# A change to a kernel

A Trainium2 kernel in raw Bass. Each change is traced through the code before it is run; then its result is given, and at the end why.

## The inputs

The reference program's inputs, by name, type and shape:

~~~text
x: float32 [2, 1024, 256]
ctx_1024: float32 [2, 64, 256]
mask_BxSxS2_ik1: int32 [2, 1024, 64]
L0_xattn_Wq: float32 [256, 256]
L0_xattn_bq: float32 [256]
L0_xattn_Wk: float32 [256, 256]
L0_xattn_bk: float32 [256]
L0_xattn_Wv: float32 [256, 256]
L0_xattn_bv: float32 [256]
L0_xattn_Wo: float32 [256, 256]
L0_xattn_bo: float32 [256]
L0_ffn_P_w: float32 [64, 256]
L0_ffn_U1: float32 [12, 64]
L0_ffn_U2: float32 [12, 64]
L0_ffn_U3: float32 [12, 64]
L0_ffn_W1: float32 [12, 256, 256]
L0_ffn_W2: float32 [12, 256, 256]
L0_ffn_b2: float32 [12, 256]
~~~

## The kernel

This version passes the check below. Parts that the changes do not touch are left out, as marked.

~~~python
from contextlib import ExitStack
import concourse.bass as bass
from concourse import mybir
ALU = mybir.AluOpType
ACT = mybir.ActivationFunctionType
AX_X = mybir.AxisListType.X
F32 = mybir.dt.float32
F32R = mybir.dt.float32r
BF16 = mybir.dt.bfloat16
I32 = mybir.dt.int32
U32 = mybir.dt.uint32
P = 128
MASKED = -2.0 ** 99
LN_EPS = 1e-5
EULER = 2.718281828459045
TOP_K = 3
def xattn_ffn_kernel(nc: bass.Bass, x, mask, ctx_t, wq_t, bq, wk_t, bk, wv_t, bv, wo_t, bo,
                     p_w, u_t, w1_t, w2_t, b2, out):
    BATCH, SEQ, D = x.shape
    KEYS = mask.shape[2]
    HEADS = 16
    DK = D // HEADS
    C = D // P
    TPB = SEQ // P
    T = BATCH * TPB
    EXPERTS = w1_t.shape[1]
    PAIRS = EXPERTS // 2
    ROUTES = 3 * EXPERTS
    HPC = P // DK
    HP = HEADS // 2
    VW = DK + 1
    CHUNKS = 2 * PAIRS
    RING = 3
    SCALE = float(DK) ** -0.5
    assert 2 * KEYS == P and C == 2 and EXPERTS % 2 == 0 and CHUNKS == T - 4
    def later(t, n):
        return not isinstance(t, int) or t >= n
    def slot1(t):
        return 0 if isinstance(t, int) and t == 0 else 2 * t - 1
    def slot2(t):
        return 2 * T - 1 if isinstance(t, int) and t == T - 1 else 2 * t + 2
    HPG = HPC // 2
    HALF = P // 2
    KBD = 7
    V_SET = KBD + 2 * BATCH
    SETUP = V_SET + 2
    ROW = 32
    SUMS = EXPERTS + 1
    BANK = (0, 1, 2, 3, 4, 6)
    ROUTE_Z, ROUTE_TOP, ROUTE_EXP, ROUTE_INDEX, ROUTE_STEPS = 1, 4, 5, 8, 14
    with ExitStack() as ctx:
        def sb(name, shape, dt=F32):
            return ctx.enter_context(nc.sbuf_tensor(name, shape, dt))
        def sem(name):
            return ctx.enter_context(nc.semaphore(name))
        x_all = sb("x_all", [P, T, D])
        mask_all = sb("mask_all", [P, T, KEYS], I32)
# ... lines 58 to 70 left out
        ident = sb("ident", [P, P])
        ones = sb("ones", [P, P])
# ... lines 73 to 75 left out
        minus_half = sb("minus_half", [P, 1])
        eps = sb("eps", [P, 1])
        waited = sb("waited", [P, 1])
        euler = sb("euler", [P, 3 * TOP_K])
        ident_b = sb("ident_b", [P, P], BF16)
        mask_bias = sb("mask_bias", [P, T, KEYS], BF16)
        ctx_dup = sb("ctx_dup", [P, C, BATCH, 2, KEYS])
# ... lines 83 to 112 left out
        xf = sb("xf", [P, D])
        xf_t = sb("xf_t", [P, C, P])
# ... lines 115 to 123 left out
        top_w = sb("top_w", [P, 3, TOP_K])
        at_e = sb("at_e", [P, 3, EXPERTS, TOP_K])
        w_at_e = sb("w_at_e", [P, 3, EXPERTS, TOP_K])
        c_new = sb("c_new", [P, 3, EXPERTS])
        c_cur = sb("c_cur", [P, 3, EXPERTS])
        c3_hlh = sb("c3_hlh", [P, 3, ROW])
        c3_t = sb("c3_t", [3 * ROW, P], F32R)
        sum1 = [sb(f"sum1_{i}", [P, D]) for i in range(2)]
        sum2 = [s_d[:, :, :].rearrange("p h k -> p (h k)")[:, i * D:(i + 1) * D] for i in range(2)]
# ... lines 133 to 136 left out
        banks = ctx.enter_context(nc.psum_tensor("banks", [P, 8, 512], F32))
# ... lines 138 to 143 left out
        ps_q = banks[:, 7, 0:D].rearrange("p (c t) -> p c t", c=C)
        ps_o_last = banks[:, 7, P:P + D]
        ps_g = banks[:, 6, 0:C * ROUTES].rearrange("p (c r) -> p c r", c=C)
        ps_t = banks[:, 5, 0:D].rearrange("p (c t) -> p c t", c=C)
        ps_c3 = banks[0:3 * ROW, 7, 0:P]
        ps_y = banks[:, 7, P:P + D]
        ps_z = banks[:, 7, P + D:P + D + ROUTES]
        def place_high_keys(engine, b, signal):
            engine.tensor_tensor(kbd_hh[:, b, :, :, :, :].rearrange("p c g h k -> p (c g) h k"),
                                 kt_hh[:, :, :, b * KEYS:(b + 1) * KEYS].rearrange("p c g k -> p (c g) k").unsqueeze(2)
                                 .to_broadcast([P, 2 * C, HPG, KEYS]),
                                 head_in[:, :].unsqueeze(1).unsqueeze(3).to_broadcast([P, 2 * C, HPG, KEYS]),
                                 ALU.mult).then_inc(signal, 1)
        def place_low_keys(engine, b, signal):
            engine.tensor_tensor(kbd_l[:, b, :, :, :],
                                 kt_l[:, :, b * KEYS:(b + 1) * KEYS].unsqueeze(2).to_broadcast([P, C, HPC, KEYS]),
                                 head_of[:, :].unsqueeze(1).unsqueeze(3).to_broadcast([P, C, HPC, KEYS]),
                                 ALU.mult).then_inc(signal, 1)
        def mask_keys(engine, b, signal):
            engine.wait_ge(mask_in[b], 16)
            engine.tensor_scalar(mask_bias[:, b * TPB:(b + 1) * TPB, :], mask_all[:, b * TPB:(b + 1) * TPB, :],
                                 0, MASKED, ALU.is_equal, ALU.mult).then_inc(signal, 1)
        def is_last(t):
            return isinstance(t, int) and t == T - 1
        def h_buffers(t):
            return (xf_h, xf_l) if is_last(t) else (h_h, h_l)
        def weights2(t):
            return c_new if is_last(t) else c_cur
        x_in = [sem(f"x_in{i}") for i in range(4)]
        k_in, q_in, v_in, o_in, ffn_in = (sem(n) for n in ("k_in", "q_in", "v_in", "o_in", "ffn_in"))
        mask_in = [sem(f"mask_in{b}") for b in range(BATCH)]
# ... lines 175 to 189 left out
        xt_done, xt_copied = sem("xt_done"), sem("xt_copied")
# ... lines 191 to 202 left out
        bn2_done, stats2_ready = sem("bn2_done"), sem("stats2_ready")
        var2_ready, rstd2_ready = sem("var2_ready"), sem("rstd2_ready")
        xf_ready, xft_done = sem("xf_ready"), sem("xft_done")
        xf_copied, xf_hi, xf_lo = sem("xf_copied"), sem("xf_hi"), sem("xf_lo")
        z_done = sem("z_done")
        route = sem("route")
        e_ready = sem("e_ready")
        c_moved = sem("c_moved")
        c3_hi, c3_lo = sem("c3_hi"), sem("c3_lo")
        c3t_done, c3t_copied = sem("c3t_done"), sem("c3t_copied")
        y_done, y_added = sem("y_done"), sem("y_added")
        pair_done = sem("pair_done")
        acc = sem("acc")
        h_ready, ht_done = sem("h_ready"), sem("ht_done")
        h_hi, h_lo = sem("h_hi"), sem("h_lo")
# ... lines 218 to 225 left out
        def _(sp):
            sp.dma_start(x_all[:, 0:1, :], x_dram[0][:, 0:1, :]).then_inc(x_in[0], 16)
            sp.dma_start(wk_sb[:, :, :], rows(wk_t)).then_inc(k_in, 16)
            sp.dma_start(wq_sb[:, :, :], rows(wq_t)).then_inc(q_in, 16)
            sp.dma_start(x_all[:, 1:2, :], x_dram[0][:, 1:2, :]).then_inc(x_in[1], 16)
            sp.dma_start(mask_all[:, 0:TPB, :], mask_dram[0]).then_inc(mask_in[0], 16)
            sp.dma_start(wv_sb[:, :, :], rows(wv_t)).then_inc(v_in, 16)
            sp.dma_start(bv_sb[:, :], bv.partition_broadcast(P)).then_inc(bv_in, 16)
            sp.dma_start(bo_sb[:, :], bo.partition_broadcast(P)).then_inc(bo_in, 16)
            sp.dma_start(x_all[:, 2:TPB, :], x_dram[0][:, 2:TPB, :]).then_inc(x_in[2], 16)
            sp.dma_start(wo_sb[:, :, :], rows(wo_t)).then_inc(o_in, 16)
            sp.dma_start(pw_sb[:, :], p_w).then_inc(ffn_in, 16)
            sp.dma_start(u_sb[:, :], u_t).then_inc(ffn_in, 16)
            for i in range(3):
                sp.dma_start(b2_sb[i * ROW:i * ROW + EXPERTS, :], b2).then_inc(ffn_in, 16)
            sp.dma_start(mask_all[:, TPB:T, :], mask_dram[1]).then_inc(mask_in[1], 16)
            sp.dma_start(x_all[:, TPB:T, :], x_dram[1]).then_inc(x_in[3], 16)
            for n in range(CHUNKS):
                layer, pair = n // PAIRS, n % PAIRS
                if n >= RING:
                    sp.wait_ge(w_split, n - RING + 1)
                sp.dma_start(stage[:, n % RING, :, :],
                             w_dram[layer][:, :, pair * 2 * D:(pair + 1) * 2 * D]).then_inc(w_in[n % RING], 16)
            def store(b, j, sums):
                sp.wait_ge(acc, sums)
                sp.dma_start(out_dram[:, b, j, :], x_all[:, j + b * TPB, :]).then_inc(stored, 16)
            for b in range(BATCH):
                with sp.Fori(0, TPB if b < BATCH - 1 else TPB - 1) as j:
                    store(b, j, 2 * SUMS * j + (2 * SUMS * b * TPB + 3 * SUMS))
            store(BATCH - 1, TPB - 1, 2 * SUMS * T)
            sp.wait_ge(stored, 16 * T)
        @block.gpsimd
        def _(pool):
# ... lines 259 to 283 left out
            def inverse_deviation(t, stats, var, out_sem):
                pool.wait_ge(stats, t + 1)
                pool.tensor_tensor(var_eps[:, :], mean_var[:, 1:2], eps[:, :], ALU.add).then_inc(var, 1)
                pool.wait_ge(var, t + 1)
                pool.tensor_tensor(rstd[:, :], var_eps[:, :], minus_half[:, :], ALU.pow).then_inc(out_sem, 1)
            def add_output_bias(t):
                pool.wait_ge(xn_ready, t + 1)
                pool.tensor_tensor(x_all[:, t, :], x_all[:, t, :], bo_sb[:, :], ALU.add).then_inc(xb_ready, 1)
            def split_weights(n, slot):
                pool.wait_ge(w_hi, n + 1)
                pool.tensor_tensor(w_l[:, n, :, :], stage[:, slot, :, :], w_h[:, n, :, :].bitcast(F32),
                                   ALU.subtract).then_inc(w_split, 1)
            def attention(t):
                inverse_deviation(t, stats_ready, var_ready, rstd_ready)
                add_output_bias(t - 1)
# ... lines 299 to 319 left out
            for n in range(CHUNKS - RING, CHUNKS):
# ... lines 321 to 325 left out
                split_weights(n, n % RING)
            def exponentials(t):
                pool.wait_ge(route, ROUTE_STEPS * t + ROUTE_EXP)
                pool.tensor_tensor(top_e[:, :], euler[:, :], top_d[:, :, :].rearrange("p r k -> p (r k)"),
                                   ALU.pow).then_inc(e_ready, 1)
            def split_c3(t):
                if is_last(t):
                    pool.wait_ge(route, ROUTE_STEPS * T)
                else:
                    pool.wait_ge(c_moved, t + 1)
                if later(t, 1):
                    pool.wait_ge(c3t_done, t)
                pool.tensor_tensor(c3_hlh[:, 0:3:2, 0:EXPERTS].bitcast(F32R),
                                   weights2(t)[:, 2:3, :].to_broadcast([P, 2, EXPERTS]),
                                   ones[:, 0:2 * EXPERTS].rearrange("p (k e) -> p k e", k=2),
                                   ALU.mult).then_inc(c3_hi, 1)
                pool.wait_ge(c3_hi, t + 1)
                pool.tensor_tensor(c3_hlh[:, 1, 0:EXPERTS], weights2(t)[:, 2, :], c3_hlh[:, 0, 0:EXPERTS],
                                   ALU.subtract).then_inc(c3_lo, 1)
            exponentials(0)
            inverse_deviation(1, stats2_ready, var2_ready, rstd2_ready)
            exponentials(1)
            split_c3(0)
            with pool.Fori(2, T) as t:
                inverse_deviation(t, stats2_ready, var2_ready, rstd2_ready)
                exponentials(t)
                split_c3(t - 1)
            split_c3(T - 1)
        @block.scalar
        def _(act):
            act.dma_start(ctx_sb[:, :, :], rows(ctx_t)).then_inc(ctx_in, 16)
            act.dma_start(bk_sb[:, :], bk).then_inc(ctx_in, 16)
            act.dma_start(bq_sb[:, :], bq).then_inc(bq_in, 16)
            def copy_xt(t):
                act.wait_ge(xt_done, t + 1)
                if later(t, 1):
                    act.wait_ge(q_done, t)
                nc.scalar.activation(xn_t[:, :, :], ps_x, ACT.Copy).then_inc(xt_copied, 1)
            def q_high(t):
                act.wait_ge(q_done, t + 1)
# ... lines 366 to 378 left out
            def exp_scores(t):
                act.wait_ge(s_ready, t + 1)
                if later(t, 1):
                    act.wait_ge(pt_done, 2 * t)
                nc.scalar.activation(prob[:, :, :], s_d[:, :, :], ACT.Exp).then_inc(p_ready, 1)
            def copy_pt(t):
                if later(t, 1):
                    act.wait_ge(pv_done, t)
                for half in range(2):
                    act.wait_ge(pt_done, 2 * t + half + 1)
                    j = half * HP // 2
                    nc.scalar.activation(prob_t[:, j:j + HP // 2, :], ps_pt[:, j:j + HP // 2, :],
                                         ACT.Copy).then_inc(pt_copied, 1)
            def a_high(t):
                act.wait_ge(at_done, t + 1)
                if later(t, 1):
                    act.wait_ge(o_done, t)
                nc.scalar.activation(a_h[:, :, :], ps_a, ACT.Copy).then_inc(a_hi, 1)
            def copy_xf(t):
                act.wait_ge(xft_done, t + 1)
                if later(t, 1):
                    act.wait_ge(z_done, t)
                    act.wait_ge(xf_lo, t)
                nc.scalar.activation(xf_t[:, :, :], ps_t, ACT.Copy).then_inc(xf_copied, 1)
                act.wait_ge(xf_copied, t + 1)
                nc.scalar.activation(xf_h[:, :, :], xf_t[:, :, :], ACT.Copy).then_inc(xf_hi, 1)
            act.wait_ge(consts_set, 8)
            nc.scalar.activation(ident_b[:, :], ident[:, :], ACT.Copy).then_inc(ident_b_set, 1)
            copy_xt(0)
            act.wait_ge(setup_dve, 3)
            for group in range(2):
                for half in range(2):
                    nc.scalar.activation(kt_hh[half * HALF:(half + 1) * HALF, :, group, :].bitcast(F32R),
                                         kt[group * HALF:(group + 1) * HALF, :, :], ACT.Copy).then_inc(kt_hh_set, 1)
            act.wait_ge(bq_in, 16)
            q_high(0)
# ... lines 415 to 429 left out
            def attention(t):
                copy_pt(t)
                a_high(t - 1)
                q_high(t + 2)
                exp_scores(t + 1)
            def split_weights(g, r):
                act.wait_ge(w_in[r], g * 16 + 16)
                nc.scalar.activation(w_h[:, g * RING + r, :, :], stage[:, r, :, :], ACT.Copy).then_inc(w_hi, 1)
# ... lines 438 to 447 left out
                if r < RING - 1:
                    copy_xt(T + 1 - RING + r)
            copy_xf(0)
            copy_pt(T - 2)
            a_high(T - 3)
            exp_scores(T - 1)
            copy_pt(T - 1)
            a_high(T - 2)
            a_high(T - 1)
            copy_xf(1)
            def h_high(t):
                act.wait_ge(ht_done, t + 1)
                nc.scalar.activation(h_buffers(t)[0][:, :, :], ps_t, ACT.Copy).then_inc(h_hi, 1)
            def copy_c3t(t):
                act.wait_ge(c3t_done, t + 1)
                nc.scalar.activation(c3_t[:, :], ps_c3, ACT.Copy).then_inc(c3t_copied, 1)
            def gelu(t, acc_count):
                act.wait_ge(acc, acc_count)
                if later(t, 1):
                    act.wait_ge(ht_done, t)
                nc.scalar.activation(h[:, :], h_in[:, :], ACT.Gelu).then_inc(h_ready, 1)
            gelu(0, SUMS)
            def experts(t):
                h_high(t)
                copy_c3t(t)
                gelu(t + 1, SUMS * 2 * (t + 1))
                copy_xf(t + 2)
            experts(0)
            with act.Fori(1, T - 2) as t:
                experts(t)
            h_high(T - 2)
            copy_c3t(T - 2)
            gelu(T - 1, SUMS * 2 * (T - 1))
            h_high(T - 1)
            copy_c3t(T - 1)
        @block.vector
        def _(dve):
            def statistics(t, src, done, ready):
                dve.bn_stats(bn[:, :], src[:, t, :]).then_inc(done, 1)
                dve.wait_ge(done, t + 1)
                dve.memset(waited[:, :], 0.0)
                dve.bn_aggr(mean_var[:, :], bn[:, :]).then_inc(ready, 1)
            def normalise(t, src, dst, rstd_sem, ready):
                dve.wait_ge(rstd_sem, t + 1)
                dve.tensor_scalar(dst[:, :], src[:, t, :], mean_var[:, 0:1], rstd[:, 0:1],
                                  ALU.subtract, ALU.mult).then_inc(ready, 1)
            def stats1(t):
                statistics(t, x_all, bn_done, stats_ready)
            def normalise1(t):
                if later(t, 1):
                    dve.wait_ge(xt_done, t)
                normalise(t, x_all, xn, rstd_ready, xn_ready)
            def normalise2(t):
                dve.wait_ge(xft_done, t)
                normalise(t, x_all, xf, rstd2_ready, xf_ready)
# ... lines 503 to 512 left out
            def max_scores(t):
                dve.wait_ge(s_done, t + 1)
                dve.tensor_reduce(s_max[:, :], ps_s, AX_X, ALU.max).then_inc(s_maxed, 1)
            def subtract_max(t):
                if later(t, 1):
                    dve.wait_ge(p_ready, t)
                dve.wait_ge(s_maxed, t + 1)
                dve.tensor_tensor(s_d[:, :, :], ps_s, s_max[:, :].unsqueeze(2).to_broadcast([P, HEADS, KEYS]),
                                  ALU.subtract).then_inc(s_ready, 1)
            def divide_by_sum(t):
                dve.wait_ge(pv_done, t + 1)
                pv = ps_v.rearrange("p (h v) -> p h v", v=VW)
                dve.reciprocal(r_sum[:, :], pv[:, :, DK]).then_inc(sum_rec, 1)
                dve.wait_ge(sum_rec, t + 1)
                if later(t, 1):
                    dve.wait_ge(at_done, t)
                dve.tensor_tensor(a_n[:, :].rearrange("p (h v) -> p h v", v=DK), pv[:, :, 0:DK],
                                  r_sum[:, :].unsqueeze(2).to_broadcast([P, HEADS, DK]),
                                  ALU.mult).then_inc(a_ready, 1)
            def a_low(t):
                dve.wait_ge(a_hi, t + 1)
                if later(t, 1):
                    dve.wait_ge(o_done, t)
                dve.tensor_tensor(a_l[:, :, :], ps_a, a_h[:, :, :].bitcast(F32), ALU.subtract).then_inc(a_lo, 1)
            def add_attention(t):
                dve.wait_ge(o_done, t + 1)
                dve.wait_ge(xb_ready, t + 1)
                o = ps_o_last if is_last(t) else ps_o
                dve.tensor_tensor(x_all[:, t, :], o, x_all[:, t, :], ALU.add).then_inc(x2_ready, 1)
# ... lines 542 to 566 left out
            def add_value_bias(b):
                dve.wait_ge(v_done, b + 1)
                for side in range(2):
                    r = slice(side * KEYS, (side + 1) * KEYS)
                    v = banks[r, 2 + b, 0:D].rearrange("p (j s v) -> p j s v", s=2, v=DK)[:, :, side, :]
                    bias = bv_sb[r, :].rearrange("p (j s v) -> p j s v", s=2, v=DK)[:, :, side, :]
                    dve.tensor_tensor(v_ext[r, b, :, side * VW:side * VW + DK], v, bias,
                                      ALU.add).then_inc(setup_dve, 1)
# ... lines 575 to 595 left out
            def attention(t):
                max_scores(t + 1)
                subtract_max(t + 1)
                a_low(t - 1)
                normalise1(t + 3)
                q_low(t + 2)
                divide_by_sum(t)
                add_attention(t - 1)
# ... lines 604 to 611 left out
            def xf_low(t):
                dve.wait_ge(xf_hi, t + 1)
                dve.tensor_tensor(xf_l[:, :, :], xf_t[:, :, :], xf_h[:, :, :].bitcast(F32), ALU.subtract).then_inc(xf_lo, 1)
            def h_low(t):
                dve.wait_ge(h_hi, t + 1)
                high, low = h_buffers(t)
                dve.tensor_tensor(low[:, :, :], ps_t, high[:, :, :].bitcast(F32), ALU.subtract).then_inc(h_lo, 1)
            def find_top(t):
                n = ROUTE_STEPS * t
                dve.wait_ge(z_done, t + 1)
                dve.tensor_copy(z_sb[:, :, :].rearrange("p r e -> p (r e)"), ps_z).then_inc(route, 1)
                dve.wait_ge(route, n + ROUTE_Z)
                dve.memset(waited[:, :], 0.0)
                for r in range(3):
                    dve.max(top[:, r, :], z_sb[:, r, :]).then_inc(route, 1)
                dve.wait_ge(route, n + ROUTE_TOP)
                if later(t, 1):
                    dve.wait_ge(e_ready, t)
                dve.tensor_tensor(top_d[:, :, :], top[:, :, 0:TOP_K],
                                  top[:, :, 0:1].to_broadcast([P, 3, TOP_K]), ALU.subtract).then_inc(route, 1)
                for r in range(3):
                    dve.max_index(top_i[:, r, :], top[:, r, :], z_sb[:, r, :]).then_inc(route, 1)
            def combine_weights(t):
                n = ROUTE_STEPS * t + ROUTE_INDEX
                dve.wait_ge(route, n)
                dve.tensor_tensor(at_e[:, :, :, :],
                                  top_i[:, :, 0:TOP_K].unsqueeze(2).to_broadcast([P, 3, EXPERTS, TOP_K]),
                                  iota_e[:, :].unsqueeze(1).unsqueeze(3).to_broadcast([P, 3, EXPERTS, TOP_K]),
                                  ALU.is_equal).then_inc(route, 1)
                dve.wait_ge(e_ready, t + 1)
                e = top_e[:, :].rearrange("p (r k) -> p r k", r=3)
                dve.tensor_reduce(e_sum[:, :], e, AX_X, ALU.add).then_inc(route, 1)
                dve.wait_ge(route, n + 2)
                dve.reciprocal(e_rec[:, :], e_sum[:, :]).then_inc(route, 1)
                dve.wait_ge(route, n + 3)
                dve.tensor_tensor(top_w[:, :, :], e, e_rec[:, :].unsqueeze(2).to_broadcast([P, 3, TOP_K]),
                                  ALU.mult).then_inc(route, 1)
                dve.wait_ge(route, n + 4)
                dve.tensor_tensor(w_at_e[:, :, :, :], at_e[:, :, :, :],
                                  top_w[:, :, :].unsqueeze(2).to_broadcast([P, 3, EXPERTS, TOP_K]),
                                  ALU.mult).then_inc(route, 1)
                dve.wait_ge(route, n + 5)
                if later(t, 1):
                    dve.wait_ge(c_moved, t)
                dve.tensor_reduce(c_new[:, :, :], w_at_e[:, :, :, :], AX_X, ALU.add).then_inc(route, 1)
            def move_weights(t):
                dve.wait_ge(route, ROUTE_STEPS * (t + 1))
                if later(t, 1):
                    dve.wait_ge(c3t_done, t)
                    dve.wait_ge(acc, SUMS * (2 * t + 1))
                dve.tensor_copy(c_cur[:, :, :], c_new[:, :, :]).then_inc(c_moved, 1)
            def sum_pair(slot, pair, weights, sums, added):
                dve.wait_ge(pair_done, PAIRS * slot + pair + 1)
                for e in (2 * pair, 2 * pair + 1):
                    product = banks[:, BANK[pair], (e % 2) * D:(e % 2 + 1) * D]
                    if pair == 0 and e >= added:
                        dve.tensor_scalar(sums[e % 2][:, :], product, weights[:, e:e + 1], None,
                                          ALU.mult).then_inc(acc, 1)
                        continue
                    if pair > 0:
                        dve.wait_ge(acc, SUMS * slot + e - 1)
                    dve.scalar_tensor_tensor(out=sums[e % 2][:, :], in0=product, scalar=weights[:, e:e + 1],
                                             in1=sums[e % 2][:, :], op0=ALU.mult, op1=ALU.add).then_inc(acc, 1)
            def last_sum(slot, sums, dst):
                dve.wait_ge(acc, SUMS * slot + EXPERTS)
                dve.tensor_tensor(dst, sums[0][:, :], sums[1][:, :], ALU.add).then_inc(acc, 1)
            def layer1_pairs(t, pairs, last=True):
                for pair in pairs:
                    if pair == 0:
                        dve.wait_ge(route, ROUTE_STEPS * (t + 1))
                    if pair == 0 and later(t, 1):
                        dve.wait_ge(h_ready, t)
                    sum_pair(slot1(t), pair, c_new[:, 0, :], sum1, 0)
                    if pair == PAIRS - 1 and last:
                        last_sum(slot1(t), sum1, h_in[:, :])
            def start_layer2(t):
                dve.wait_ge(y_done, t + 1)
                if is_last(t):
                    dve.wait_ge(acc, SUMS * slot2(t))
                dve.tensor_tensor(sum2[0][:, :], ps_y, x_all[:, t, :], ALU.add).then_inc(y_added, 1)
                dve.wait_ge(y_added, t + 1)
                if not is_last(t):
                    dve.wait_ge(c_moved, t + 1)
            def layer2_pairs(t, pairs):
                for pair in pairs:
                    sum_pair(slot2(t), pair, weights2(t)[:, 1, :], sum2, 1)
                    if pair == PAIRS - 1:
                        last_sum(slot2(t), sum2, x_all[:, t, :])
            max_scores(T - 2)
# ... lines 701 to 714 left out
            combine_weights(0)
            normalise2(1)
            layer1_pairs(0, range(0, 2))
            a_low(T - 2)
            divide_by_sum(T - 1)
            add_attention(T - 2)
            layer1_pairs(0, range(2, 3))
            a_low(T - 1)
            layer1_pairs(0, range(3, PAIRS), last=False)
            add_attention(T - 1)
            xf_low(1)
            last_sum(0, sum1, h_in[:, :])
            find_top(1)
            move_weights(0)
            combine_weights(1)
            def experts(t, ahead=True):
                if ahead:
                    statistics(t + 2, x_all, bn2_done, stats2_ready)
                layer1_pairs(t + 1, range(0, 3))
                h_low(t)
                if ahead:
                    normalise2(t + 2)
                layer1_pairs(t + 1, range(3, PAIRS))
                start_layer2(t)
                layer2_pairs(t, range(0, 1))
                if ahead:
                    xf_low(t + 2)
                layer2_pairs(t, range(1, 4))
                if ahead:
                    find_top(t + 2)
                else:
                    h_low(t + 1)
                layer2_pairs(t, range(4, PAIRS))
                if ahead:
                    move_weights(t + 1)
                    combine_weights(t + 2)
            experts(0)
            with dve.Fori(1, T - 2) as t:
                experts(t)
            experts(T - 2, ahead=False)
            start_layer2(T - 1)
            layer2_pairs(T - 1, range(PAIRS))
        @block.tensor
        def _(pe):
            def split_product(dst, left, right):
                (lh, ll), (rh, rl) = left, right
                terms = [(c, a, b) for c in range(C) for a, b in ((lh, rh), (ll, rh), (lh, rl))]
                for i, (c, a, b) in enumerate(terms):
                    ins = pe.matmul(dst, a(c), b(c), start=(i == 0), stop=(i == len(terms) - 1))
                return ins
            def whole(w):
                return lambda c: w[:, c, :]
            def keys_project(m):
                for c in range(C):
                    ins = pe.matmul(banks[:, 0, m * P:(m + 1) * P], wk_sb[:, c, m * P:(m + 1) * P],
                                    ctx_sb[:, c, :], start=(c == 0), stop=(c == C - 1))
                ins.then_inc(kt_done, 1)
            def values_project(b):
                pe.wait_ge(v_in, 16)
                pe.wait_ge(setup_dve, 1)
                for c in range(C):
                    ins = pe.matmul(banks[:, 2 + b, 0:D], ctx_dup[:, c, b, :, :].rearrange("p s k -> p (s k)"),
                                    wv_sb[:, c, :], start=(c == 0), stop=(c == C - 1))
                ins.then_inc(v_done, 1)
            def router_weights():
                pe.wait_ge(ffn_in, 80)
                for c in range(C):
                    ins = pe.matmul(ps_g[:, c, :], pw_sb[:, c * P:(c + 1) * P],
                                    u_sb[:, :], start=True, stop=True)
                ins.then_inc(g_done, 1)
            def transpose_x(t):
                pe.wait_ge(xn_ready, t + 1)
                if later(t, 1):
                    pe.wait_ge(xt_copied, t)
                for c in range(C):
                    ins = pe.transpose(ps_x[:, c, :], xn[:, c * P:(c + 1) * P], ident[:, :])
                ins.then_inc(xt_done, 1)
            def queries(t):
                pe.wait_ge(xt_copied, t + 1)
                if later(t, 1):
                    pe.wait_ge(q_copied, C * t)
                for m in range(C):
                    for c in range(C):
                        ins = pe.matmul(ps_q[:, m, :], wq_sb[:, c, m * P:(m + 1) * P], xn_t[:, c, :],
                                        start=(c == 0), stop=(c == C - 1))
                ins.then_inc(q_done, 1)
# ... lines 801 to 814 left out
            def transpose_probs(t):
                pe.wait_ge(p_ready, t + 1)
                if later(t, 1):
                    pe.wait_ge(pt_copied, 2 * t)
                for half in range(2):
                    for j in range(half * HP // 2, (half + 1) * HP // 2):
                        ins = pe.transpose(ps_pt[:, j, :], prob[:, 2 * j:2 * j + 2, :].rearrange("p h k -> p (h k)"),
                                           ident[:, :])
                    ins.then_inc(pt_done, 1)
            def weigh_values(t, b):
                if later(t, 1):
                    pe.wait_ge(a_ready, t)
                for half in range(2):
                    pe.wait_ge(pt_copied, 2 * t + half + 1)
                    for j in range(half * HP // 2, (half + 1) * HP // 2):
                        ins = pe.matmul(ps_v[:, j * 2 * VW:(j + 1) * 2 * VW], prob_t[:, j, :], v_ext[:, b, j, :],
                                        start=True, stop=True)
                ins.then_inc(pv_done, 1)
            def transpose_a(t):
                pe.wait_ge(a_ready, t + 1)
                if later(t, 1):
                    pe.wait_ge(x2_ready, t)
                else:
                    pe.wait_ge(setup_dve, V_SET + 1)
                for c in range(C):
                    ins = pe.transpose(ps_a[:, c, :], a_n[:, c * P:(c + 1) * P], ident[:, :])
                ins.then_inc(at_done, 1)
            def output_project(t):
                if isinstance(t, int) and t == 0:
                    pe.wait_ge(wo_lo, 1)
                pe.wait_ge(a_lo, t + 1)
                o = ps_o_last if is_last(t) else ps_o
                split_product(o, (whole(a_h), whole(a_l)), (whole(wo_h), whole(wo_l))).then_inc(o_done, 1)
            def transpose_xf(t):
                pe.wait_ge(xf_ready, t + 1)
                if later(t, 2):
                    pe.wait_ge(h_lo, t - 1)
                else:
                    pe.wait_ge(xf_copied if t else xt_copied, 1 if t else T)
                for c in range(C):
                    ins = pe.transpose(ps_t[:, c, :], xf[:, c * P:(c + 1) * P], ident[:, :])
                ins.then_inc(xft_done, 1)
            def logits(t):
                pe.wait_ge(xf_copied, t + 1)
                if later(t, 2):
                    pe.wait_ge(y_added, t - 1)
                elif t == 1:
                    pe.wait_ge(x2_ready, T)
                for c in range(C):
                    ins = pe.matmul(ps_z, xf_t[:, c, :], router_w[:, c, :], start=(c == 0), stop=(c == C - 1))
                ins.then_inc(z_done, 1)
            def transpose_h(t):
                pe.wait_ge(h_ready, t + 1)
                n = min(t + 2, T) if isinstance(t, int) else t + 2
                pe.wait_ge(xf_copied, n)
                for c in range(C):
                    ins = pe.transpose(ps_t[:, c, :], h[:, c * P:(c + 1) * P], ident[:, :])
                ins.then_inc(ht_done, 1)
            def transpose_c3(t):
                pe.wait_ge(c3_lo, t + 1)
                if later(t, 1):
                    pe.wait_ge(y_added, t)
                pe.transpose(ps_c3, c3_hlh[:, :, :].rearrange("p k r -> p (k r)"), ident[:, :]).then_inc(c3t_done, 1)
            def expert_bias(t):
                pe.wait_ge(c3t_copied, t + 1)
                pe.matmul(ps_y, c3_t[:, :], b2_hhl[:, :], start=True, stop=True).then_inc(y_done, 1)
            def expert_pairs(slot, pairs, left, layer):
                for pair in pairs:
                    if later(slot, 1):
                        pe.wait_ge(acc, SUMS * slot - SUMS + 2 * pair + 2)
                    n = layer * PAIRS + pair
                    split_product(banks[:, BANK[pair], :], left,
                                  (lambda c: w_h[:, n, c, :], lambda c: w_l[:, n, c, :])).then_inc(pair_done, 1)
# ... lines 888 to 912 left out
            def attention(t, b, b_next):
                scores(t + 1, b_next)
                transpose_probs(t)
                transpose_a(t - 1)
                queries(t + 2)
                weigh_values(t, b)
                output_project(t - 1)
# ... lines 920 to 949 left out
            output_project(T - 1)
            logits(1)
            pe.wait_ge(w_split, CHUNKS)
            def experts(t, ahead=True):
                pe.wait_ge(xf_lo, t + 2)
                expert_pairs(slot1(t + 1), range(0, 3), xf_parts, 0)
                transpose_h(t)
                transpose_c3(t)
                expert_pairs(slot1(t + 1), range(3, PAIRS), xf_parts, 0)
                expert_bias(t)
                pe.wait_ge(h_lo, t + 1)
                if ahead:
                    transpose_xf(t + 2)
                expert_pairs(slot2(t), range(0, 3), h_parts, 1)
                if ahead:
                    logits(t + 2)
                else:
                    transpose_h(t + 1)
                    transpose_c3(t + 1)
                expert_pairs(slot2(t), range(3, PAIRS), h_parts, 1)
            experts(0)
            with pe.Fori(1, T - 2) as t:
                experts(t)
            experts(T - 2, ahead=False)
            expert_bias(T - 1)
            pe.wait_ge(h_lo, T)
            expert_pairs(2 * T - 1, range(PAIRS), [whole(part) for part in h_buffers(T - 1)], 1)
_INS = ["x", "mask", "ctx_t", "wq_t", "bq", "wk_t", "bk", "wv_t", "bv", "wo_t", "bo", "p_w", "u_t", "w1_t", "w2_t", "b2"]
_OUTS = [((2, 1024, 256), "float32")]
def kernel(x, ctx_1024, mask_BxSxS2_ik1, L0_xattn_Wq, L0_xattn_bq, L0_xattn_Wk, L0_xattn_bk, L0_xattn_Wv,
# ... lines 980 to 1001 left out
    for name in _INS:
        a = _np.ascontiguousarray(laid_out[name])
        arrays[f"in_{name}_dram"] = a
        args.append(nc.dram_tensor(f"in_{name}_dram", a.shape, _mybir.dt.from_np(a.dtype), kind="ExternalInput").ap())
    for i, (shape, dtype) in enumerate(_OUTS):
        dt = _mybir.dt.from_np(_np.dtype(dtype))
        args.append(nc.dram_tensor(f"out_{i}_dram", shape, dt, kind="ExternalOutput").ap())
# ... lines 1009 to 1012 left out
~~~

## The check

Each version is built for the chip and then run in the instruction-level simulator with its race detector on. The run must end, and the outputs must be finite and agree with the reference within bounds. A version can fail by a data race, a semaphore race, a deadlock, NaN or inf, wrong values, a read of memory that it has not written, or a refusal by the build. The simulator fills memory that was never written with NaN and refuses most reads of bytes that still belong to an earlier tile.

## Change 1, to the kernel above

~~~diff
--- before.py
+++ after.py
@@ -76,6 +76,7 @@
         minus_half = sb("minus_half", [P, 1])
         eps = sb("eps", [P, 1])
         waited = sb("waited", [P, 1])
+        waited_p = sb("waited_p", [P, 1])
         euler = sb("euler", [P, 3 * TOP_K])
         ident_b = sb("ident_b", [P, P], BF16)
         mask_bias = sb("mask_bias", [P, T, KEYS], BF16)
@@ -124,8 +125,6 @@
         top_w = sb("top_w", [P, 3, TOP_K])
         at_e = sb("at_e", [P, 3, EXPERTS, TOP_K])
         w_at_e = sb("w_at_e", [P, 3, EXPERTS, TOP_K])
-        c_new = sb("c_new", [P, 3, EXPERTS])
-        c_cur = sb("c_cur", [P, 3, EXPERTS])
         c3_hlh = sb("c3_hlh", [P, 3, ROW])
         c3_t = sb("c3_t", [3 * ROW, P], F32R)
         sum1 = [sb(f"sum1_{i}", [P, D]) for i in range(2)]
@@ -144,7 +143,8 @@
         ps_q = banks[:, 7, 0:D].rearrange("p (c t) -> p c t", c=C)
         ps_o_last = banks[:, 7, P:P + D]
         ps_g = banks[:, 6, 0:C * ROUTES].rearrange("p (c r) -> p c r", c=C)
-        ps_t = banks[:, 5, 0:D].rearrange("p (c t) -> p c t", c=C)
+        ps_h = banks[:, 5, 0:D].rearrange("p (c t) -> p c t", c=C)
+        ps_xf = banks[:, 5, D:2 * D].rearrange("p (c t) -> p c t", c=C)
         ps_c3 = banks[0:3 * ROW, 7, 0:P]
         ps_y = banks[:, 7, P:P + D]
         ps_z = banks[:, 7, P + D:P + D + ROUTES]
@@ -167,8 +167,8 @@
             return isinstance(t, int) and t == T - 1
         def h_buffers(t):
             return (xf_h, xf_l) if is_last(t) else (h_h, h_l)
-        def weights2(t):
-            return c_new if is_last(t) else c_cur
+        def combine_row(t, r):
+            return mask_all[:, t, r * EXPERTS:(r + 1) * EXPERTS].bitcast(F32)
         x_in = [sem(f"x_in{i}") for i in range(4)]
         k_in, q_in, v_in, o_in, ffn_in = (sem(n) for n in ("k_in", "q_in", "v_in", "o_in", "ffn_in"))
         mask_in = [sem(f"mask_in{b}") for b in range(BATCH)]
@@ -207,7 +207,6 @@
         z_done = sem("z_done")
         route = sem("route")
         e_ready = sem("e_ready")
-        c_moved = sem("c_moved")
         c3_hi, c3_lo = sem("c3_hi"), sem("c3_lo")
         c3t_done, c3t_copied = sem("c3t_done"), sem("c3t_copied")
         y_done, y_added = sem("y_done"), sem("y_added")
@@ -329,28 +328,32 @@
                 pool.tensor_tensor(top_e[:, :], euler[:, :], top_d[:, :, :].rearrange("p r k -> p (r k)"),
                                    ALU.pow).then_inc(e_ready, 1)
             def split_c3(t):
-                if is_last(t):
-                    pool.wait_ge(route, ROUTE_STEPS * T)
-                else:
-                    pool.wait_ge(c_moved, t + 1)
+                pool.wait_ge(route, ROUTE_STEPS * (t + 1))
                 if later(t, 1):
                     pool.wait_ge(c3t_done, t)
+                pool.tensor_tensor(waited_p[:, :], ones[:, 0:1], ones[:, 0:1], ALU.mult)
                 pool.tensor_tensor(c3_hlh[:, 0:3:2, 0:EXPERTS].bitcast(F32R),
-                                   weights2(t)[:, 2:3, :].to_broadcast([P, 2, EXPERTS]),
+                                   combine_row(t, 2).unsqueeze(1).to_broadcast([P, 2, EXPERTS]),
                                    ones[:, 0:2 * EXPERTS].rearrange("p (k e) -> p k e", k=2),
                                    ALU.mult).then_inc(c3_hi, 1)
                 pool.wait_ge(c3_hi, t + 1)
-                pool.tensor_tensor(c3_hlh[:, 1, 0:EXPERTS], weights2(t)[:, 2, :], c3_hlh[:, 0, 0:EXPERTS],
+                pool.tensor_tensor(waited_p[:, :], ones[:, 0:1], ones[:, 0:1], ALU.mult)
+                pool.tensor_tensor(c3_hlh[:, 1, 0:EXPERTS], combine_row(t, 2), c3_hlh[:, 0, 0:EXPERTS],
                                    ALU.subtract).then_inc(c3_lo, 1)
             exponentials(0)
             inverse_deviation(1, stats2_ready, var2_ready, rstd2_ready)
+            split_c3(0)
+            inverse_deviation(2, stats2_ready, var2_ready, rstd2_ready)
             exponentials(1)
-            split_c3(0)
-            with pool.Fori(2, T) as t:
-                inverse_deviation(t, stats2_ready, var2_ready, rstd2_ready)
+            split_c3(1)
+            inverse_deviation(3, stats2_ready, var2_ready, rstd2_ready)
+            with pool.Fori(2, T - 2) as t:
                 exponentials(t)
-                split_c3(t - 1)
-            split_c3(T - 1)
+                split_c3(t)
+                inverse_deviation(t + 2, stats2_ready, var2_ready, rstd2_ready)
+            for t in range(T - 2, T):
+                exponentials(t)
+                split_c3(t)
         @block.scalar
         def _(act):
             act.dma_start(ctx_sb[:, :, :], rows(ctx_t)).then_inc(ctx_in, 16)
@@ -399,8 +402,13 @@
                 if later(t, 1):
                     act.wait_ge(z_done, t)
                     act.wait_ge(xf_lo, t)
-                nc.scalar.activation(xf_t[:, :, :], ps_t, ACT.Copy).then_inc(xf_copied, 1)
+                if later(t, 3):
+                    act.wait_ge(h_lo, t - 2)
+                nc.scalar.activation(xf_t[:, :, :], ps_xf, ACT.Copy).then_inc(xf_copied, 1)
+            def xf_high(t):
                 act.wait_ge(xf_copied, t + 1)
+                if later(t, 1):
+                    act.wait_ge(pair_done, PAIRS * slot1(t - 1) + PAIRS)
                 nc.scalar.activation(xf_h[:, :, :], xf_t[:, :, :], ACT.Copy).then_inc(xf_hi, 1)
             act.wait_ge(consts_set, 8)
             nc.scalar.activation(ident_b[:, :], ident[:, :], ACT.Copy).then_inc(ident_b_set, 1)
@@ -448,6 +456,7 @@
                 if r < RING - 1:
                     copy_xt(T + 1 - RING + r)
             copy_xf(0)
+            xf_high(0)
             copy_pt(T - 2)
             a_high(T - 3)
             exp_scores(T - 1)
@@ -455,11 +464,16 @@
             a_high(T - 2)
             a_high(T - 1)
             copy_xf(1)
+            xf_high(1)
             def h_high(t):
                 act.wait_ge(ht_done, t + 1)
-                nc.scalar.activation(h_buffers(t)[0][:, :, :], ps_t, ACT.Copy).then_inc(h_hi, 1)
+                if later(T - 4, t):
+                    act.wait_ge(xft_done, t + 4)
+                nc.scalar.activation(h_buffers(t)[0][:, :, :], ps_h, ACT.Copy).then_inc(h_hi, 1)
             def copy_c3t(t):
                 act.wait_ge(c3t_done, t + 1)
+                if later(T - 2, t):
+                    act.wait_ge(route, ROUTE_STEPS * (t + 1) + ROUTE_Z)
                 nc.scalar.activation(c3_t[:, :], ps_c3, ACT.Copy).then_inc(c3t_copied, 1)
             def gelu(t, acc_count):
                 act.wait_ge(acc, acc_count)
@@ -467,19 +481,24 @@
                     act.wait_ge(ht_done, t)
                 nc.scalar.activation(h[:, :], h_in[:, :], ACT.Gelu).then_inc(h_ready, 1)
             gelu(0, SUMS)
-            def experts(t):
+            act.wait_ge(c3t_done, 1)
+            act.wait_ge(route, ROUTE_STEPS + ROUTE_Z)
+            nc.scalar.activation(c3_t[:, :], ps_c3, ACT.Copy).then_inc(c3t_copied, 1)
+            copy_xf(2)
+            def experts(t, left):
                 h_high(t)
-                copy_c3t(t)
+                copy_c3t(t + 1)
+                if left > 2:
+                    xf_high(t + 2)
                 gelu(t + 1, SUMS * 2 * (t + 1))
-                copy_xf(t + 2)
-            experts(0)
-            with act.Fori(1, T - 2) as t:
-                experts(t)
-            h_high(T - 2)
-            copy_c3t(T - 2)
-            gelu(T - 1, SUMS * 2 * (T - 1))
+                if left > 3:
+                    copy_xf(t + 3)
+            experts(0, T)
+            with act.Fori(1, T - 3) as t:
+                experts(t, T)
+            experts(T - 3, 3)
+            experts(T - 2, 2)
             h_high(T - 1)
-            copy_c3t(T - 1)
         @block.vector
         def _(dve):
             def statistics(t, src, done, ready):
@@ -615,10 +634,12 @@
             def h_low(t):
                 dve.wait_ge(h_hi, t + 1)
                 high, low = h_buffers(t)
-                dve.tensor_tensor(low[:, :, :], ps_t, high[:, :, :].bitcast(F32), ALU.subtract).then_inc(h_lo, 1)
+                dve.tensor_tensor(low[:, :, :], ps_h, high[:, :, :].bitcast(F32), ALU.subtract).then_inc(h_lo, 1)
             def find_top(t):
                 n = ROUTE_STEPS * t
                 dve.wait_ge(z_done, t + 1)
+                if later(t, 1):
+                    dve.wait_ge(c3t_done, t)
                 dve.tensor_copy(z_sb[:, :, :].rearrange("p r e -> p (r e)"), ps_z).then_inc(route, 1)
                 dve.wait_ge(route, n + ROUTE_Z)
                 dve.memset(waited[:, :], 0.0)
@@ -651,15 +672,8 @@
                                   top_w[:, :, :].unsqueeze(2).to_broadcast([P, 3, EXPERTS, TOP_K]),
                                   ALU.mult).then_inc(route, 1)
                 dve.wait_ge(route, n + 5)
-                if later(t, 1):
-                    dve.wait_ge(c_moved, t)
-                dve.tensor_reduce(c_new[:, :, :], w_at_e[:, :, :, :], AX_X, ALU.add).then_inc(route, 1)
-            def move_weights(t):
-                dve.wait_ge(route, ROUTE_STEPS * (t + 1))
-                if later(t, 1):
-                    dve.wait_ge(c3t_done, t)
-                    dve.wait_ge(acc, SUMS * (2 * t + 1))
-                dve.tensor_copy(c_cur[:, :, :], c_new[:, :, :]).then_inc(c_moved, 1)
+                dve.tensor_reduce(mask_all[:, t, 0:ROUTES].bitcast(F32).rearrange("p (r e) -> p r e", r=3),
+                                  w_at_e[:, :, :, :], AX_X, ALU.add).then_inc(route, 1)
             def sum_pair(slot, pair, weights, sums, added):
                 dve.wait_ge(pair_done, PAIRS * slot + pair + 1)
                 for e in (2 * pair, 2 * pair + 1):
@@ -681,20 +695,19 @@
                         dve.wait_ge(route, ROUTE_STEPS * (t + 1))
                     if pair == 0 and later(t, 1):
                         dve.wait_ge(h_ready, t)
-                    sum_pair(slot1(t), pair, c_new[:, 0, :], sum1, 0)
+                    sum_pair(slot1(t), pair, combine_row(t, 0), sum1, 0)
                     if pair == PAIRS - 1 and last:
                         last_sum(slot1(t), sum1, h_in[:, :])
             def start_layer2(t):
                 dve.wait_ge(y_done, t + 1)
+                dve.wait_ge(c3t_copied, t + 1 if is_last(t) else t + 2)
                 if is_last(t):
                     dve.wait_ge(acc, SUMS * slot2(t))
                 dve.tensor_tensor(sum2[0][:, :], ps_y, x_all[:, t, :], ALU.add).then_inc(y_added, 1)
                 dve.wait_ge(y_added, t + 1)
-                if not is_last(t):
-                    dve.wait_ge(c_moved, t + 1)
             def layer2_pairs(t, pairs):
                 for pair in pairs:
-                    sum_pair(slot2(t), pair, weights2(t)[:, 1, :], sum2, 1)
+                    sum_pair(slot2(t), pair, combine_row(t, 1), sum2, 1)
                     if pair == PAIRS - 1:
                         last_sum(slot2(t), sum2, x_all[:, t, :])
             max_scores(T - 2)
@@ -715,6 +728,7 @@
             combine_weights(0)
             normalise2(1)
             layer1_pairs(0, range(0, 2))
+            statistics(2, x_all, bn2_done, stats2_ready)
             a_low(T - 2)
             divide_by_sum(T - 1)
             add_attention(T - 2)
@@ -724,34 +738,37 @@
             add_attention(T - 1)
             xf_low(1)
             last_sum(0, sum1, h_in[:, :])
+            normalise2(2)
             find_top(1)
-            move_weights(0)
+            statistics(3, x_all, bn2_done, stats2_ready)
             combine_weights(1)
-            def experts(t, ahead=True):
-                if ahead:
-                    statistics(t + 2, x_all, bn2_done, stats2_ready)
+            normalise2(3)
+            def experts(t, left):
                 layer1_pairs(t + 1, range(0, 3))
                 h_low(t)
-                if ahead:
-                    normalise2(t + 2)
+                if left > 2:
+                    find_top(t + 2)
+                if left > 4:
+                    statistics(t + 4, x_all, bn2_done, stats2_ready)
                 layer1_pairs(t + 1, range(3, PAIRS))
                 start_layer2(t)
                 layer2_pairs(t, range(0, 1))
-                if ahead:
+                if left > 2:
                     xf_low(t + 2)
-                layer2_pairs(t, range(1, 4))
-                if ahead:
-                    find_top(t + 2)
+                layer2_pairs(t, range(1, 3))
+                if left > 2:
+                    combine_weights(t + 2)
                 else:
                     h_low(t + 1)
-                layer2_pairs(t, range(4, PAIRS))
-                if ahead:
-                    move_weights(t + 1)
-                    combine_weights(t + 2)
-            experts(0)
-            with dve.Fori(1, T - 2) as t:
-                experts(t)
-            experts(T - 2, ahead=False)
+                if left > 4:
+                    normalise2(t + 4)
+                layer2_pairs(t, range(3, PAIRS))
+            experts(0, T)
+            with dve.Fori(1, T - 4) as t:
+                experts(t, T)
+            experts(T - 4, 4)
+            experts(T - 3, 3)
+            experts(T - 2, 2)
             start_layer2(T - 1)
             layer2_pairs(T - 1, range(PAIRS))
         @block.tensor
@@ -847,33 +864,33 @@
                 split_product(o, (whole(a_h), whole(a_l)), (whole(wo_h), whole(wo_l))).then_inc(o_done, 1)
             def transpose_xf(t):
                 pe.wait_ge(xf_ready, t + 1)
-                if later(t, 2):
-                    pe.wait_ge(h_lo, t - 1)
+                if later(t, 1):
+                    pe.wait_ge(xf_copied, t)
                 else:
-                    pe.wait_ge(xf_copied if t else xt_copied, 1 if t else T)
+                    pe.wait_ge(xt_copied, T)
                 for c in range(C):
-                    ins = pe.transpose(ps_t[:, c, :], xf[:, c * P:(c + 1) * P], ident[:, :])
+                    ins = pe.transpose(ps_xf[:, c, :], xf[:, c * P:(c + 1) * P], ident[:, :])
                 ins.then_inc(xft_done, 1)
             def logits(t):
                 pe.wait_ge(xf_copied, t + 1)
-                if later(t, 2):
-                    pe.wait_ge(y_added, t - 1)
+                if later(t, 3):
+                    pe.wait_ge(y_added, t - 2)
                 elif t == 1:
                     pe.wait_ge(x2_ready, T)
+                if later(t, 2):
+                    pe.wait_ge(c3t_copied, t - 1)
                 for c in range(C):
                     ins = pe.matmul(ps_z, xf_t[:, c, :], router_w[:, c, :], start=(c == 0), stop=(c == C - 1))
                 ins.then_inc(z_done, 1)
             def transpose_h(t):
                 pe.wait_ge(h_ready, t + 1)
-                n = min(t + 2, T) if isinstance(t, int) else t + 2
-                pe.wait_ge(xf_copied, n)
+                if later(t, 1):
+                    pe.wait_ge(h_lo, t)
                 for c in range(C):
-                    ins = pe.transpose(ps_t[:, c, :], h[:, c * P:(c + 1) * P], ident[:, :])
+                    ins = pe.transpose(ps_h[:, c, :], h[:, c * P:(c + 1) * P], ident[:, :])
                 ins.then_inc(ht_done, 1)
             def transpose_c3(t):
                 pe.wait_ge(c3_lo, t + 1)
-                if later(t, 1):
-                    pe.wait_ge(y_added, t)
                 pe.transpose(ps_c3, c3_hlh[:, :, :].rearrange("p k r -> p (k r)"), ident[:, :]).then_inc(c3t_done, 1)
             def expert_bias(t):
                 pe.wait_ge(c3t_copied, t + 1)
@@ -950,28 +967,34 @@
             output_project(T - 1)
             logits(1)
             pe.wait_ge(w_split, CHUNKS)
-            def experts(t, ahead=True):
+            transpose_c3(0)
+            transpose_xf(2)
+            def experts(t, left):
                 pe.wait_ge(xf_lo, t + 2)
                 expert_pairs(slot1(t + 1), range(0, 3), xf_parts, 0)
+                pe.wait_ge(xf_copied, min(t + 3, T) if isinstance(t, int) else t + 3)
+                if left > 2:
+                    logits(t + 2)
+                expert_bias(t)
+                transpose_c3(t + 1)
                 transpose_h(t)
-                transpose_c3(t)
+                if left > 3:
+                    transpose_xf(t + 3)
                 expert_pairs(slot1(t + 1), range(3, PAIRS), xf_parts, 0)
-                expert_bias(t)
                 pe.wait_ge(h_lo, t + 1)
-                if ahead:
-                    transpose_xf(t + 2)
-                expert_pairs(slot2(t), range(0, 3), h_parts, 1)
-                if ahead:
-                    logits(t + 2)
+                if left > 2:
+                    expert_pairs(slot2(t), range(PAIRS), h_parts, 1)
                 else:
+                    expert_pairs(slot2(t), range(0, 3), h_parts, 1)
+                    pe.wait_ge(y_added, t + 1)
+                    expert_bias(t + 1)
                     transpose_h(t + 1)
-                    transpose_c3(t + 1)
-                expert_pairs(slot2(t), range(3, PAIRS), h_parts, 1)
-            experts(0)
-            with pe.Fori(1, T - 2) as t:
-                experts(t)
-            experts(T - 2, ahead=False)
-            expert_bias(T - 1)
+                    expert_pairs(slot2(t), range(3, PAIRS), h_parts, 1)
+            experts(0, T)
+            with pe.Fori(1, T - 3) as t:
+                experts(t, T)
+            experts(T - 3, 3)
+            experts(T - 2, 2)
             pe.wait_ge(h_lo, T)
             expert_pairs(2 * T - 1, range(PAIRS), [whole(part) for part in h_buffers(T - 1)], 1)
 _INS = ["x", "mask", "ctx_t", "wq_t", "bq", "wk_t", "bk", "wv_t", "bv", "wo_t", "bo", "p_w", "u_t", "w1_t", "w2_t", "b2"]
~~~

### Trace

**Step 1. The hunks, in order.**
- `waited_p`, `[P,1]` fp32, is new. `c_new` and `c_cur` go.
- `ps_t` becomes `ps_h` (bank 5, columns 0:256) and `ps_xf` (bank 5, columns 256:512).
- `weights2` becomes `combine_row`, a view into `mask_all[:, t, ...]`. Semaphore `c_moved` goes.
- Pool: `split_c3` waits on `route`, and two `waited_p` writes are added. The calls are reordered.
- Scalar: `copy_xf` and `xf_high` are separated. `h_high`, `copy_c3t` and the schedule change.
- Vector: `find_top` waits for `c3t_done`, the reduce writes `mask_all`, `move_weights` goes, and `start_layer2` waits for `c3t_copied`. Statistics run four tiles ahead.
- Tensor: new waits in `transpose_xf`, `logits` and `transpose_h`. `transpose_c3` loses its `y_added` wait. The loop is reordered.

**Step 2. Sizes and names.** `BANK` has six entries, so PAIRS = 6, EXPERTS = 12, ROUTES = 36 and SUMS = 13. CHUNKS = 12 gives T = 16. KEYS = 64, so 36 words fit in one row of `mask_all`. int32 viewed as fp32 keeps 4-byte alignment. SBUF shrinks slightly. Every printed use of the removed names is replaced.

**Step 3. Are the mask bytes still needed when weights replace them?** `mask_keys` turns `mask_all` into `mask_bias` with a signal. The scores of all tiles derive from that, and the first reduce into `mask_all` follows `max_scores(T - 2)`. The waits that use those signals are partly left out (scores). On the printed lines the mask is consumed during attention. Each tile then has its own row, so no later reduce overwrites a row still being read. That replaces the removed `c_moved` wait before the reduce and the `c3t_done` and `acc` waits of `move_weights`.

**Step 4. Are the weights written before they are read?** `layer1_pairs` waits `route >= 14(t+1)` at pair 0, and `split_c3` waits for the same value. Layer 2 of tile t runs on Vector after that wait. Tile 0 needs 14 and tile 15 needs 224, which is 16 × 14. RAW is closed.

**Step 5. Pool order.** The prologue is exponentials 0, deviation 1, split 0, deviation 2, exponentials 1, split 1, deviation 3. Vector supplies `statistics(2)`, `normalise2(2)`, `find_top(1)`, `statistics(3)`, `combine_weights(1)`, `normalise2(3)`. Deviation 3 sits behind split 1, which needs `route` 28 and `c3t_done` 1. Both come before `normalise2(3)`. The loop t = 2..13 produces deviations 4..15, and splits 14 and 15 follow. `mean_var` and `rstd` alternate strictly between statistics and normalise. Is a repeated `waited_p` write unordered? The second follows the wait on `c3_hi`, and the next tile's follows `c3t_done`, which itself follows `c3_lo`. It is ordered.

**Step 6. Bank 7: z, y and c3 share it, so may two engines meet there?** Tensor in trip t issues `logits(t+2)`, `expert_bias(t)`, `transpose_c3(t+1)`. Readers, in order:
- Vector's `find_top(t+2)` waits `z_done` t+3 and `c3t_done` t+2, so all three writes are over.
- Scalar's `copy_c3t(t+1)` waits `route` 14(t+2)+1, which is the z copy.
- Vector's `start_layer2(t)` waits `c3t_copied` t+2.
- Tensor's next write, `logits(t+3)`, waits `y_added` t+1 and `c3t_copied` t+2.

The Trainium skill's PSUM page says different engines on one bank and quadrant collide even at disjoint columns; this chain separates them.

**Step 7. Bank 7 at the ends.** Start: `logits(1)` follows `x2_ready` 16, then `transpose_c3(0)`. `find_top(1)` waits `c3t_done` 1, and the hand-written copy waits `route` 15. `logits(2)` waits `c3t_copied` 1. End: trip 14 has no logits, so what protects y of tile 13 from `expert_bias(14)`? Slot 29 pair 0 waits `acc` 29·13−13+2 = 366. That needs layer 2 pair 0 of tile 13 (slot 28 starts at 364), and Vector passed `y_added` 14 before it. `expert_bias(14)` waits `c3t_copied` 15. `copy_c3t(15)` omits its route wait, as no tile 16 exists. `start_layer2(14)` waits for copy 16, and `expert_bias(15)` follows `y_added` 15. `start_layer2(15)` waits `c3t_copied` 16.

**Step 8. Bank 5: two halves, three engines.** Tensor writes `transpose_h(t)`, then `transpose_xf(t+3)`. `h_high(t)` waits `xft_done` t+4, so both are done. `h_low(t)` follows `h_hi`. `copy_xf(t+3)` waits `h_lo` t+1. The next `transpose_h(t+1)` waits `h_lo` t+1, and the bare `xf_copied` t+4 wait precedes it. Trip 12 gives `xft_done` 16; trip 13 skips the wait, as there is no transpose 16. Trip 0: `copy_xf(2)` precedes `xf_copied` 3. The attention-phase tenant of the bank is in unprinted lines.

**Step 9. Comparison with a loop variable.** `later(T - 4, t)` and `later(T - 2, t)` evaluate `12 >= t` and `14 >= t` on a register expression inside Fori. A truthy result emits the wait that Step 8 needs; falsehood would expose bank 5, and an exception would stop the build. The Trainium skill does not say which. Every loop value, 1..12, ought to take the wait. The same residual doubt holds for `weights[:, e:e + 1]`, now a pointer scalar at a register-held offset.

**Step 10. Operand buffers.** `xf_high(t+2)` waits `pair_done` 6(2t+1)+6, so layer 1 of tile t+1 has read `xf_h`. `xf_low` follows `xf_hi`, which covers `xf_l` too. `copy_xf(t+3)` waits `z_done` t+3 and `xf_lo` t+3, covering `xf_t`. `h_high(15)` writes `xf_h` after `ht_done` 16, issued after slot 29. The Trainium skill's TensorE page states that MATMULs complete in program order. `c3_t` is rewritten only after `c3t_done` t+2, which follows `expert_bias(t)`.

**Step 11. Is there a cycle?** Trip 0: Tensor needs `xf_copied` 3, which needs `transpose_xf(2)`, `normalise2(2)` and `xf_lo` 2, all in the prologue. `transpose_c3(1)` needs split 1. `transpose_xf(3)` needs `normalise2(3)`. `h_high(0)`, `h_low(0)`, `find_top(2)`, `copy_c3t(1)`, `start_layer2(0)` then run in turn. `xf_high(2)` needs pairs to 12, which Tensor issues after `transpose_xf(3)` without needing `gelu(1)`. Trip 6 shifts the same dependencies: `normalise2(10)` needs `xft_done` 10, from this trip, and deviation 10, behind split 8. Trip 14: `y_added` 15 needs `y_done` 15 and copy 16, both available, and `transpose_h(15)` needs `gelu(15)` at `acc` 390, which slot 29 ends on. No cycle forms.

**Step 12. Weighing.** No printed access lacks an order. The riskiest is bank 5, where the upper half is now written beside `ps_h`; `act.wait_ge(xft_done, t + 4)` closes it, together with `h_lo` in `copy_xf`. What is left is the builder's handling of the symbolic comparison and of the dynamic scalar. The forecast is a pass.

Verdict before the run: it passes the check (chance of passing: 77 in 100).

### Result

The version passed the check. It also gave the right result on a Trainium2 chip.

## Why change 1 passed

A near version failed with a data race:

~~~text
PsumBankConflict: PSUM bank conflict (core 0): DVE READ(banks) and the earlier PE WRITE(banks) both use PSUM bank 7, partitions 0-31, and nothing orders them: the earlier instruction is PE instruction #663 and engine DVE is only synchronized with PE instructions through #662.
Prior Instruction I-2491 :  PE Matmult wait:S[c3_lo]>=1 out=[dt.float32@banks_set+3584:[[4096, 96], [1, 128]]] in=[dt.float32@ident_set:[[128, 128], [1, 128]], dt.float32@c3_hlh_set:[[96, 128], [1, 96]]] start_tensor_calc=True stop_tensor_calc=True is_transpose=True tile_size=(128, 128) tile_position=(0, 0)  update:S[c3t_done]++1
[cut]
~~~

From that version to this one:

~~~diff
--- before.py
+++ after.py
@@ -77,4 +77,5 @@
         eps = sb("eps", [P, 1])
         waited = sb("waited", [P, 1])
+        waited_p = sb("waited_p", [P, 1])
         euler = sb("euler", [P, 3 * TOP_K])
         ident_b = sb("ident_b", [P, P], BF16)
@@ -331,4 +332,5 @@
                 if later(t, 1):
                     pool.wait_ge(c3t_done, t)
+                pool.tensor_tensor(waited_p[:, :], ones[:, 0:1], ones[:, 0:1], ALU.mult)
                 pool.tensor_tensor(c3_hlh[:, 0:3:2, 0:EXPERTS].bitcast(F32R),
                                    combine_row(t, 2).unsqueeze(1).to_broadcast([P, 2, EXPERTS]),
@@ -336,4 +338,5 @@
                                    ALU.mult).then_inc(c3_hi, 1)
                 pool.wait_ge(c3_hi, t + 1)
+                pool.tensor_tensor(waited_p[:, :], ones[:, 0:1], ones[:, 0:1], ALU.mult)
                 pool.tensor_tensor(c3_hlh[:, 1, 0:EXPERTS], combine_row(t, 2), c3_hlh[:, 0, 0:EXPERTS],
                                    ALU.subtract).then_inc(c3_lo, 1)
@@ -636,4 +639,6 @@
                 n = ROUTE_STEPS * t
                 dve.wait_ge(z_done, t + 1)
+                if later(t, 1):
+                    dve.wait_ge(c3t_done, t)
                 dve.tensor_copy(z_sb[:, :, :].rearrange("p r e -> p (r e)"), ps_z).then_inc(route, 1)
                 dve.wait_ge(route, n + ROUTE_Z)
~~~

The new order breaks most easily in bank 7, which holds `ps_z`, `ps_y` and `ps_c3`. In the earlier kernel `transpose_c3(0)` waited on `c3_lo`, which needed `c_moved`, and Vector ran `move_weights(0)` only after `find_top(1)`. That indirect chain kept Tensor out of the bank during the z copy. The change removes `c_moved`: `split_c3(0)` needs only `route` 14, so the transpose can follow `logits(1)` while Vector copies `ps_z`.

The added `dve.wait_ge(c3t_done, t)` in `find_top` restores the order. With it, `find_top(1)` reads after `transpose_c3(0)`, and `find_top(t + 2)` reads after `transpose_c3(t + 1)`.

The near version lacks that wait. Its message names a Tensor transpose with `wait:S[c3_lo]>=1` and `update:S[c3t_done]++1`, which is `transpose_c3(0)`, against a DVE read of bank 7. The read is likely the `ps_z` copy of `find_top(1)`: `z_done` orders DVE only through an earlier Tensor instruction (`through #662`, transpose `#663`).

The columns are disjoint, but the skill's PSUM page makes bank × quadrant the unit of collision, and the message calls it a bank conflict. The `waited_p` writes do not touch PSUM.

The trace in hindsight. The forecast was right. Step 6 decided it: it put `find_top(t+2)` behind `z_done` t+3 and `c3t_done` t+2, the wait that the near version lacks, and step 7 repeated this for `find_top(1)`. Recounted: 366, 364 and 390 for `acc`, `route` 15, `pair_done` 12 and `xft_done` 16 all hold. 

Step 12 ranked bank 5 as riskiest, while the near version broke in bank 7, already closed in step 6. Steps 3 and 8 rested partly on left-out lines, and step 9 left builder behaviour open. The pass settles that the build accepts `later(T - 4, t)` with a loop variable and the scalar at a register-held offset, and that the checker saw no conflict with the earlier bank 5 tenant.

To carry over. When a change removes a semaphore or lets a Tensor write issue earlier, list every reader of every region in that PSUM bank and check that each waits for the last Tensor write issued before it may read, even where the columns are disjoint.
